# Last chunk: moving the scale store to the sync queue, and reordering the early gather and the PSUM sum that forms the first expert unit

A Trainium2 kernel in raw Bass, reviewed for correctness before it was run.

## The reference

~~~python
import numpy as np
import jax
import jax.numpy as jnp
def _softmax(x, axis=-1):
    return jax.nn.softmax(x, axis=axis)
def _gelu(x):
    return jax.nn.gelu(x, approximate=True)
def _silu(x):
    return jax.nn.silu(x)
def _sigmoid(x):
    return jax.nn.sigmoid(x)
def _layernorm(x, axis=-1, eps=1e-05):
    m = jnp.mean(x, axis=axis, keepdims=True)
    v = jnp.var(x, axis=axis, keepdims=True)
    return (x - m) / jnp.sqrt(v + eps)
def _scatter_add(tgt, idx, src, axis=0):
    return tgt.at[idx].add(src)
def _segment_sum(src, seg, n):
    return jax.ops.segment_sum(src, seg, n)
kernel_name = 'mk_flamingo_gated_d1_seqx_r4_d6f9ee'
def setup_inputs(seed: int=0):
    np.random.seed(seed)
    _w = jnp.asarray
    def _rec_inputs():
        import jax
        import jax.numpy as jnp
        _rk = jax.random.key(seed)
        x = 7.22e-05 + 1 * jax.random.normal(jax.random.fold_in(_rk, 1), (16, 100, 512), jnp.float32)
        _lenS = 100 - jax.random.randint(jax.random.fold_in(_rk, 7), (16,), 0, max(1, 100 // 4) + 1, jnp.int32)
        _lenS2 = 361 - jax.random.randint(jax.random.fold_in(_rk, 8), (16,), 0, max(1, 361 // 4) + 1, jnp.int32)
        _ctx_512P = jax.random.normal(jax.random.fold_in(_rk, 11), (16, 16, 128), jnp.float32)
        _ctx_512c = jax.random.dirichlet(jax.random.fold_in(_rk, 511), 0.3 * jnp.ones((16,), jnp.float32), (16, 361))
        _ctx_512t = jnp.einsum('bsk,bkd->bsd', _ctx_512c, _ctx_512P)
        _ctx_512t = _ctx_512t * jax.lax.rsqrt(jnp.mean(jnp.square(_ctx_512t)) + 1e-12) * 0.953939
        ctx_512 = -0.000514642 + 1.00011 * (_ctx_512t + 0.3 * jax.random.normal(jax.random.fold_in(_rk, 611), (16, 361, 128), jnp.float32))
        _g = jax.random.normal(jax.random.fold_in(_rk, 9001), (2, 1), jnp.float32)
        _g = jnp.sign(_g) * jnp.maximum(jnp.abs(_g), 1.0) + (_g == 0) * 1.0
        g_xattn = _g[0]
        g_ffn = _g[1]
        return (x, ctx_512, g_xattn, g_ffn)
    x, ctx_512, g_xattn, g_ffn = _rec_inputs()
    def _L0_xattn_setup():
        import jax, jax.numpy as jnp
        import numpy as np
        B, S, H, NH, L = (2, 512, 512, 16, 128)
        HD = H // NH
        key = jax.random.key(seed)
        k1, k2, k3, k4, k5 = jax.random.split(key, 5)
        scale = 0.02
        return {'q': jax.random.normal(k1, (B, S, H), dtype=jnp.float32), 'latent_kv': jax.random.normal(k2, (B, S, L), dtype=jnp.float32), 'Wq': jax.random.normal(k3, (H, H), dtype=jnp.float32) * scale, 'Wkv_expand': jax.random.normal(k4, (2 * H, L), dtype=jnp.float32) * scale, 'Wout': jax.random.normal(k5, (H, H), dtype=jnp.float32) * scale}
    _L0_xattn_all = _L0_xattn_setup()
    _L0_xattn_in = {k: v for k, v in _L0_xattn_all.items() if k in ('Wq', 'Wkv_expand', 'Wout')}
    del _L0_xattn_all
    def _L0_ffn_setup():
        import jax, jax.numpy as jnp
        import numpy as np
        H, I, E = (512, 1024, 8)
        B, S = (2, 512)
        key = jax.random.key(seed)
        ks = jax.random.split(key, 5)
        scale = 0.02
        return {'hidden_states': jax.random.normal(ks[0], (B, S, H), dtype=jnp.float32), 'router_w': jax.random.normal(ks[1], (H, E), dtype=jnp.float32) * scale, 'gate_w': jax.random.normal(ks[2], (E, H, I), dtype=jnp.float32) * scale, 'up_w': jax.random.normal(ks[3], (E, H, I), dtype=jnp.float32) * scale, 'down_w': jax.random.normal(ks[4], (E, I, H), dtype=jnp.float32) * scale}
    _L0_ffn_all = _L0_ffn_setup()
    _L0_ffn_in = {k: v for k, v in _L0_ffn_all.items() if k in ('router_w', 'gate_w', 'up_w', 'down_w')}
    del _L0_ffn_all
    return {'x': x, 'ctx_512': ctx_512, 'g_xattn': g_xattn, 'g_ffn': g_ffn, 'L0_xattn_Wq': _L0_xattn_in['Wq'], 'L0_xattn_Wkv_expand': _L0_xattn_in['Wkv_expand'], 'L0_xattn_Wout': _L0_xattn_in['Wout'], 'L0_ffn_router_w': _L0_ffn_in['router_w'], 'L0_ffn_gate_w': _L0_ffn_in['gate_w'], 'L0_ffn_up_w': _L0_ffn_in['up_w'], 'L0_ffn_down_w': _L0_ffn_in['down_w']}
def reference(x, ctx_512, g_xattn, g_ffn, L0_xattn_Wq, L0_xattn_Wkv_expand, L0_xattn_Wout, L0_ffn_router_w, L0_ffn_gate_w, L0_ffn_up_w, L0_ffn_down_w):
    import jax
    import jax.numpy as jnp
    def _L0_xattn_ref(q, latent_kv, Wq, Wkv_expand, Wout):
        import jax, jax.numpy as jnp
        import numpy as np
        B, S, H, NH, L = (2, 512, 512, 16, 128)
        HD = H // NH
        b, sq, _ = q.shape
        sk = latent_kv.shape[1]
        qp = q @ Wq.T
        kv = latent_kv @ Wkv_expand.T
        k, v = jnp.split(kv, 2, axis=-1)
        qh = qp.reshape(b, sq, NH, HD).transpose(0, 2, 1, 3)
        kh = k.reshape(b, sk, NH, HD).transpose(0, 2, 1, 3)
        vh = v.reshape(b, sk, NH, HD).transpose(0, 2, 1, 3)
        inv_sqrt_d = 1.0 / jnp.sqrt(jnp.float32(HD))
        scores = jnp.einsum('bhqd,bhkd->bhqk', qh, kh) * inv_sqrt_d
        causal = jnp.tril(jnp.ones((sq, sk), dtype=bool))
        scores = jnp.where(causal, scores, jnp.finfo(scores.dtype).min)
        attn = jax.nn.softmax(scores, axis=-1)
        out = jnp.einsum('bhqk,bhkd->bhqd', attn, vh)
        out = out.transpose(0, 2, 1, 3).reshape(b, sq, H)
        return out @ Wout.T
    def _L0_ffn_ref(hidden_states, router_w, gate_w, up_w, down_w):
        import jax, jax.numpy as jnp
        import numpy as np
        H, I, E = (512, 1024, 8)
        B, S = (2, 512)
        hidden_shape = hidden_states.shape
        x = hidden_states.reshape(-1, hidden_shape[-1])
        route = jax.nn.sigmoid(x @ router_w)
        max_ind = jnp.argmax(route, axis=1)
        max_prob = jnp.take_along_axis(route, max_ind[:, None], axis=1)
        out = jnp.zeros_like(x)
        num_experts = gate_w.shape[0]
        for e in range(num_experts):
            mask = (max_ind == e)[:, None]
            h = jax.nn.silu(x @ gate_w[e]) * (x @ up_w[e])
            out = out + jnp.where(mask, h @ down_w[e], 0.0)
        out = out * max_prob
        return out.reshape(hidden_shape)
    x = x + jnp.tanh(g_xattn[0]) * _L0_xattn_ref(_layernorm(x, axis=-1), ctx_512, L0_xattn_Wq, L0_xattn_Wkv_expand, L0_xattn_Wout)
    x = x + jnp.tanh(g_ffn[0]) * _L0_ffn_ref(_layernorm(x, axis=-1), L0_ffn_router_w, L0_ffn_gate_w, L0_ffn_up_w, L0_ffn_down_w)
    return x
_drawn_inputs = setup_inputs
def setup_inputs(seed=0):
    import zlib
    import numpy as np
    out = dict(_drawn_inputs(seed))
    spreads = {}
    factors = {'L0_xattn_Wq': 27.611}
    for name, (base, spread) in spreads.items():
        noise = np.random.default_rng([zlib.crc32(name.encode()), seed]).standard_normal(out[name].shape)
        drawn = base * np.exp(spread * noise) if base else spread * noise
        out[name] = jnp.asarray(drawn.astype(out[name].dtype))
    for name, factor in factors.items():
        out[name] = (out[name] * factor).astype(out[name].dtype)
    return out
~~~

## The kernel before

This version passed the check below.

Parts that the change does not touch are left out, as marked.

~~~python
from contextlib import ExitStack
import concourse.bass as bass
from concourse import mybir
F32 = mybir.dt.float32
F32R = mybir.dt.float32r
BF16 = mybir.dt.bfloat16
I32 = mybir.dt.int32
ALU = mybir.AluOpType
ACT = mybir.ActivationFunctionType
AX = mybir.AxisListType
P = 128
BANK = 512
EPS = 1e-5
MASKED = -3.0e38
OUT_OF_BOUNDS = 1 << 20
class Signal:
    def __init__(self, sem, per, credit=0):
        self.sem, self.per, self.credit = sem, per, credit
    def after(self, turn, count):
        return turn * self.per + (self.credit + count)
class Chain:
    def __init__(self, eng, sem, per):
# ... lines 23 to 35 left out
def flamingo_block(nc, x, ctx, g_xattn, g_ffn, Wq, Wkv, Wout, router_w, gate_w, up_w, down_w, out):
    B, S, H = x.shape
    L = ctx.shape[2]
    E, _, I = gate_w.shape
    HD = 32
    NH = H // HD
    T = B * S
    KC = H // P
    CB = 4
    NCH = B // CB
    CT = CB * S
    HP = P // HD
    NT = CB * KC
    SCALE = HD ** -0.5
    CAP = 224
    TT = 2
    TR = CAP // TT
    BLOCKS = -(-T // CAP)
    SLOTS = BLOCKS * CAP
    MORE = E * (BLOCKS - 1)
    UNITS_MAX = E + (T - E) // CAP
    NJ = 4
    JW = I // NJ
    JC = JW // P
    DEEP = 3
    KEEP = 2 * HP
    XW = H + 8
# ... lines 63 to 67 left out
    x1_rows = nc.dram_tensor("x1_rows", [T, XW], F32, kind="Internal").ap()
    x2_rows = nc.dram_tensor("x2_rows", [T, H], F32, kind="Internal").ap()
    token_table = nc.dram_tensor("token_table", [E * SLOTS, 1], I32, kind="Internal").ap()
    unit_table = nc.dram_tensor("unit_table", [UNITS_MAX, 2], I32, kind="Internal").ap()
    st = ExitStack()
    with st:
        def sb(name, shape, dt):
            return st.enter_context(nc.sbuf_tensor(name, shape, dt))
        def sem(name):
            return st.enter_context(nc.semaphore(name))
# ... lines 78 to 169 left out
        banks = [st.enter_context(nc.psum_tensor(f"bank{i}", [P, BANK], F32)) for i in range(8)]
# ... lines 171 to 216 left out
        max_done = Signal(sem("max_done"), NT)
        exp_done = Signal(sem("exp_done"), NT, HP)
        inv_done = Signal(sem("inv_done"), NT)
        probs = Signal(sem("probs"), NT, HP)
        pT_ready = Signal(sem("pT_ready"), NT, DEEP)
        pT_copied = Signal(sem("pT_copied"), NT, NT)
        o_ready = Signal(sem("o_ready"), CB, 2)
        ao_hi_done = Signal(sem("ao_hi_done"), CB)
        ao_lo_done = Signal(sem("ao_lo_done"), CB)
        y_ready = Signal(sem("y_ready"), CB, 1)
        x1_done = Signal(sem("x1_done"), CB, 2)
        ln2_ready = Signal(sem("ln2_ready"), 1)
        x2_done = Signal(sem("x2_done"), CB)
        x2T_ready = Signal(sem("x2T_ready"), CB)
        x2T_copied = Signal(sem("x2T_copied"), CB)
        logits_ready = Signal(sem("logits_ready"), 1)
        ex_t_done = Signal(sem("ex_t_done"), 1)
        ex_ready = Signal(sem("ex_ready"), 1)
        ex_done = Signal(sem("ex_done"), 0)
        hot_done = Signal(sem("hot_done"), 1)
        rank_ready = Signal(sem("rank_ready"), 1)
        rank_used = Signal(sem("rank_used"), 1, 2)
        slots_done = Signal(sem("slots_done"), 1)
        x1_stored = Signal(sem("x1_stored"), 16, 16)
        x2_stored = Signal(sem("x2_stored"), 16, 16)
        tok_scattered = Signal(sem("tok_scattered"), 16 * (CB + 1), 16 * 3)
        dve_chain = sem("dve_chain")
        rows_known = sem("rows_known")
        wait_passed, pe_wait_passed = sem("wait_passed"), sem("pe_wait_passed")
        early_cleared, early_loaded, early_gathered = sem("early_cleared"), sem("early_loaded"), sem("early_gathered")
        mean_ready, router_centred, in_unit_done = sem("mean_ready"), sem("router_centred"), sem("in_unit_done")
        units_scattered = sem("units_scattered")
        units_loaded = sem("units_loaded")
        raw_loaded = [[Signal(sem(f"raw_loaded{w}_{s}"), 16 * NJ // 2) for s in range(2)] for w in range(3)]
        w_hi = [Signal(sem(f"w_hi{w}"), NJ) for w in range(3)]
        w_lo = [Signal(sem(f"w_lo{w}"), NJ, 2) for w in range(3)]
        gu_ready = Signal(sem("gu_ready"), NJ, 2)
        dn_done = Signal(sem("dn_done"), NJ, 2)
        y_done = Signal(sem("y_done"), TT - 1)
        silu_done = Signal(sem("silu_done"), NJ, 2)
        h_done = Signal(sem("h_done"), NJ, 2)
        h_hi_done = Signal(sem("h_hi_done"), NJ, 1)
        h_lo_done = Signal(sem("h_lo_done"), NJ, 1)
        idx_next_loaded = Signal(sem("idx_next_loaded"), 16)
        idx_now_loaded = Signal(sem("idx_now_loaded"), 16)
# ... lines 262 to 269 left out
        CONSTS = 21
        block = st.enter_context(nc.Block())
        @block.sync
        def _(sp):
# ... lines 274 to 283 left out
            def load_chunk(c):
                sp.wait_ge(xn_done.sem, xn_done.after(c, 0))
                sp.dma_start(xt[0:S], x_chunk[bass.ds(c, 1)].rearrange("c s i d -> (c s) i d")).then_inc(xt_loaded.sem, 16)
                sp.wait_ge(cT_ready.sem, cT_ready.after(c, 0))
                sp.dma_start(ctx_t[0:S], ctx_chunk[bass.ds(c, 1)].rearrange("c s i d -> (c s) i d")).then_inc(ctx_loaded.sem, 16)
            def load_residual(c, i):
                sp.wait_ge(x1_done.sem, x1_done.after(c, i - 1))
                sp.dma_start(xr[0:S, i % 2, :], xf[bass.ds(c * CT + i * S, S), :]).then_inc(xr_loaded[i % 2].sem, 16)
            def store_x1(c):
                sp.wait_ge(x1_done.sem, x1_done.after(c, CB))
                sp.dma_start(x1_rows[bass.ds(c * CT, CT), 0:H].rearrange("(i s) d -> s i d", s=S), x1[0:S, :, 0:H]
                             ).then_inc(x1_stored.sem, 16)
            def store_x2(c):
                sp.wait_ge(x2_done.sem, x2_done.after(c, CB))
                sp.dma_start(x2_rows[bass.ds(c * CT, CT), :].rearrange("(i s) d -> s i d", s=S), x2[0:S]).then_inc(x2_stored.sem, 16)
            def rows_of_chunk(c, load_next):
                load_residual(c, 2)
# ... lines 301 to 308 left out
            for i in range(2):
                load_residual(0, i)
            with sp.Fori(0, NCH - 2) as c:
                rows_of_chunk(c, True)
            rows_of_chunk(NCH - 2, False)
            def load_weights(e, u, j, w):
                s = j % 2
                part = slice(j * JW, (j + 1) * JW)
                src = (gate_w[bass.ds(e, 1), :, part], up_w[bass.ds(e, 1), :, part], down_w[bass.ds(e, 1), part, :])[w]
                sp.wait_ge(w_lo[w].sem, w_lo[w].after(u, j - 1))
                sp.dma_start(raw[:, s, w, :].rearrange("p (k n) -> p k n", k=KC if w < 2 else JC),
                             src.rearrange("e (k p) n -> p (e k) n", p=P)).then_inc(raw_loaded[w][s].sem, 16)
            def load_step(e, u, j):
                for w in range(3):
                    load_weights(e, u, j, w)
            for w in range(3):
                load_weights(0, 0, 0, w)
            load_weights(0, 0, 1, 0)
            load_residual(NCH - 1, 2)
            sp.wait_ge(s_ready.sem, s_ready.after(NCH, 0))
            for w in range(1, 3):
                load_weights(0, 0, 1, w)
            load_residual(NCH - 1, 3)
            sp.wait_ge(tok_scattered.sem, tok_scattered.after(NCH - 1, 0))
            sp.dma_start(idx_now[0:TR], token_table[0:CAP, :].rearrange("(p t) o -> p (t o)", p=TR)).then_inc(early_loaded, 16)
            store_x1(NCH - 1)
            store_x2(NCH - 1)
            for j in range(2, NJ):
                load_step(0, 0, j)
            sp.wait_ge(units_loaded, 16)
            sp.wait_ge(rows_known, 1)
            more = sp.value_load(more_units[0:1, 0:1], min_val=0, max_val=UNITS_MAX - E)
            with sp.Fori(1, more + E) as u:
                e = sp.value_load(units[0:1, bass.ds(u * 2, 1)], min_val=0, max_val=E - 1)
                for j in range(NJ):
                    load_step(e, u, j)
        @block.gpsimd
        def _(pool):
            for s in (xn_done, probs, unit_sent):
                pool.sem_inc(s.sem, s.credit)
            nc.gpsimd.memset(ident[:], 0.0).then_inc(consts, 1)
            nc.gpsimd.memset(eye[:], 0.0).then_inc(consts, 1)
            nc.gpsimd.memset(mask[:], 0.0).then_inc(consts, 1)
            nc.gpsimd.memset(before[:], 1.0).then_inc(consts, 1)
# ... lines 353 to 357 left out
            pool.wait_ge(consts, 9)
            nc.gpsimd.affine_select(out=ident[:], in_=ident[:], compare_op=ALU.not_equal, fill=1.0, base=0,
                                    pattern=[[-1, P]], channel_multiplier=1).then_inc(consts, 1)
            nc.gpsimd.affine_select(out=eye[:], in_=eye[:], compare_op=ALU.not_equal, fill=1.0, base=0,
# ... lines 362 to 368 left out
            nc.gpsimd.iota(rev_e[:], [[-1, E]], base=E, channel_multiplier=0,
                           allow_small_or_imprecise_dtypes=True).then_inc(consts, 1)
            nc.gpsimd.iota(next_slot[:], [[SLOTS, E]], base=0, channel_multiplier=0,
                           allow_small_or_imprecise_dtypes=True).then_inc(consts, 1)
            nc.gpsimd.iota(thr[:], [[SLOTS, E], [CAP, BLOCKS - 1]], base=CAP, channel_multiplier=0,
                           allow_small_or_imprecise_dtypes=True).then_inc(consts, 1)
            nc.gpsimd.iota(slot_of[:], [[1, TT], [TT, TR]], base=0, channel_multiplier=0,
                           allow_small_or_imprecise_dtypes=True).then_inc(consts, 1)
            nc.gpsimd.iota(tok_f[:], [[S, CB]], base=0, channel_multiplier=1,
                           allow_small_or_imprecise_dtypes=True).then_inc(consts, 1)
            nc.gpsimd.iota(first_rows[:, 0:1], [[0, 1]], base=0, channel_multiplier=1).then_inc(consts, 1)
            nc.gpsimd.iota(first_rows[:, 1:2], [[0, 1]], base=0, channel_multiplier=SLOTS).then_inc(consts, 1)
            pool.wait_ge(consts, CONSTS)
            nc.gpsimd.dma_start(token_table.rearrange("(p n) o -> p (n o)", p=P), empty[:]).then_inc(tok_scattered.sem, 16)
            nc.gpsimd.dma_start(unit_table[0:E, :], first_rows[:]).then_inc(tok_scattered.sem, 16)
            nc.gpsimd.dma_start(unit_table[E:UNITS_MAX, :], first_rows[0:UNITS_MAX - E, :]).then_inc(tok_scattered.sem, 16)
            def normalise(dst, src, ln, i):
                return nc.gpsimd.tensor_scalar(dst[0:S, i, :], src[0:S, i, 0:H], ln.rstd[0:S, i:i + 1],
# ... lines 387 to 403 left out
            def normalise_late(c):
                pool.wait_ge(ln2_ready.sem, ln2_ready.after(c, 3))
                pool.sem_inc(wait_passed, 1)
                normalise(x2, x1, norm2, CB - 1).then_inc(x2_done.sem, 1)
            def clear_early(c):
                pool.wait_ge(xT_ready.sem, xT_ready.after(c, CB))
                nc.gpsimd.memset(early[0:TR, 0:TT, :], 0.0).then_inc(early_cleared, 1)
            def gather_early(c):
                pool.wait_ge(early_cleared, 1)
# ... lines 413 to 415 left out
                for t in range(TT):
                    nc.gpsimd.indirect_dma_start(early[0:TR, t, :], None, x2_rows[0:T - CT, :],
                                                 bass.IndirectOffsetOnAxis(ap=idx_now[0:TR, t:t + 1], axis=0),
                                                 bounds_check=T - CT - 1, oob_is_err=False).then_inc(early_gathered, 16)
            def scatter_row(part, i):
                nc.gpsimd.indirect_dma_start(token_table, bass.IndirectOffsetOnAxis(ap=part.slot_i[0:S, i:i + 1], axis=0),
                                             part.tok_i[0:S, i:i + 1], None).then_inc(tok_scattered.sem, 16)
            def scatter_tokens(c, part):
                pool.wait_ge(slots_done.sem, slots_done.after(c, part.number + 1))
# ... lines 425 to 427 left out
            def scatter_token(c, part, i):
# ... lines 429 to 431 left out
                scatter_row(part, i)
            def store_scale(c, part):
                nc.gpsimd.dma_start(x1_rows[bass.ds(c * CT, CT), H:XW].rearrange("(i s) d -> s i d", s=S), part.scale[0:S]
                                    ).then_inc(tok_scattered.sem, 16)
            def attend(c, first):
                normalise_tokens(c + 1, 0)
# ... lines 438 to 454 left out
                scale_probs(c, 9)
                scale_probs(c, 10)
                scale_probs(c, 11)
                scale_probs(c, 12)
                scale_probs(c, 13)
                scale_probs(c, 14)
                scale_probs(c, 15)
                if not first:
                    scatter_tokens(c - 1, whole)
                    store_scale(c - 1, whole)
            def attend_last(c):
                scale_probs(c, 0)
                scale_probs(c, 1)
                scale_probs(c, 2)
                scale_probs(c, 3)
                scale_probs(c, 4)
                scale_probs(c, 5)
                scale_probs(c, 6)
                clear_early(c)
                scale_probs(c, 7)
                normalise_rows(c - 1, 0)
                normalise_rows(c - 1, 1)
                normalise_rows(c - 1, 2)
                normalise_rows(c - 1, 3)
                scale_probs(c, 8)
                scale_probs(c, 9)
                scale_probs(c, 10)
                scale_probs(c, 11)
                scale_probs(c, 12)
                scale_probs(c, 13)
                scatter_token(c - 1, whole, 0)
                scatter_token(c - 1, whole, 1)
                store_scale(c - 1, whole)
                scale_probs(c, 14)
                scale_probs(c, 15)
                scatter_token(c - 1, whole, 2)
                scatter_token(c - 1, whole, 3)
                gather_early(c)
                normalise_rows(c, 0)
                normalise_rows(c, 1)
                normalise_rows(c, 2)
                normalise_late(c)
            for i in range(CB):
                normalise_tokens(0, i)
            pool.wait_ge(small_loaded, 48)
            nc.gpsimd.tensor_copy(router_wide[:, :, 0:E], router[:]).then_inc(router_widened, 1)
            nc.gpsimd.memset(x1[:], 0.0).then_inc(x1_cleared, 1)
            pool.wait_ge(tok_scattered.sem, tok_scattered.after(0, 0))
            attend(0, True)
            with pool.Fori(0, NCH - 2) as c:
                attend(c + 1, False)
            attend_last(NCH - 1)
            def gather_tokens(u):
                for t in range(TT):
                    nc.gpsimd.indirect_dma_start(xg[0:TR, t, :], None, x2_rows,
                                                 bass.IndirectOffsetOnAxis(ap=idx_next[0:TR, t:t + 1], axis=0),
                                                 bounds_check=T - 1, oob_is_err=False).then_inc(xg_loaded.sem, 16)
            def gather_next(base, u):
                pool.wait_ge(g_lo_done.sem, g_lo_done.after(u, 0))
# ... lines 514 to 518 left out
            def gather_now(base, u):
# ... lines 520 to 523 left out
                for t in range(TT):
                    nc.gpsimd.indirect_dma_start(x1g[0:TR, t, :], None, x1_rows,
                                                 bass.IndirectOffsetOnAxis(ap=idx_now[0:TR, t:t + 1], axis=0),
                                                 bounds_check=T - 1, oob_is_err=False).then_inc(x1g_loaded.sem, 16)
            def send_rows(u):
                for t in range(TT):
                    pool.wait_ge(rows_done.sem, rows_done.after(u, t + 1))
                    pool.sem_inc(wait_passed, 1)
                    nc.gpsimd.indirect_dma_start(of, bass.IndirectOffsetOnAxis(ap=idx_now[0:TR, t:t + 1], axis=0),
                                                 rows[0:TR, t, :], None, bounds_check=T - 1,
                                                 oob_is_err=False).then_inc(rows_sent.sem, 16)
            def wait_sent(u):
                pool.wait_ge(rows_sent.sem, rows_sent.after(u, 16 * TT))
                pool.sem_inc(unit_sent.sem, 1)
            def first_slot(u):
                return pool.value_load(units[0:1, bass.ds(u * 2 + 1, 1)], min_val=0, max_val=slot_max)
            slot_max = E * SLOTS - CAP
            scatter_tokens(NCH - 1, last_parts[0])
            pool.wait_ge(rows_known, 1)
            nc.gpsimd.indirect_dma_start(unit_table, bass.IndirectOffsetOnAxis(ap=u_slot[0:MORE, :], axis=0),
                                         unit_row[0:MORE, :], None, bounds_check=UNITS_MAX - 1,
                                         oob_is_err=False).then_inc(units_scattered, 16)
            scatter_tokens(NCH - 1, last_parts[1])
            pool.wait_ge(units_scattered, 16)
            nc.gpsimd.dma_start(units[:], unit_table.rearrange("(a u) w -> a (u w)", a=1)).then_inc(units_loaded, 16)
            store_scale(NCH - 1, last_parts[1])
            pool.wait_ge(x1_stored.sem, x1_stored.after(NCH, 0))
            pool.wait_ge(x2_stored.sem, x2_stored.after(NCH, 0))
            pool.wait_ge(tok_scattered.sem, tok_scattered.after(NCH, 0))
            pool.wait_ge(units_loaded, 16)
            more = pool.value_load(more_units[0:1, 0:1], min_val=0, max_val=UNITS_MAX - E)
            gather_next(first_slot(1), 1)
            gather_now(0, 0)
            with pool.Fori(0, more + (E - 2)) as u:
                gather_next(first_slot(u + 2), u + 2)
                send_rows(u)
                wait_sent(u)
                gather_now(first_slot(u + 1), u + 1)
            last = more + (E - 1)
            send_rows(last - 1)
            wait_sent(last - 1)
            gather_now(first_slot(last), last)
            send_rows(last)
            wait_sent(last)
        @block.scalar
        def _(act):
            def copy(dst, src):
# ... lines 571 to 581 left out
            def split_context(c, bank=misc_b):
                act.wait_ge(cT_ready.sem, cT_ready.after(c, 1))
                copy(c_hi[:], bank[:, 0:CT]).then_inc(c_hi_done.sem, 1)
            def keep(c, t):
                act.wait_ge(kq_ready.sem, kq_ready.after(c, t + 1))
# ... lines 587 to 603 left out
            def exp_logits(c):
                act.wait_ge(logits_ready.sem, logits_ready.after(c, 1))
                nc.scalar.activation(ex_t[:], whole.logits, ACT.Exp, scale=-1.0).then_inc(ex_t_done.sem, 1)
            def exponentials(c, n):
                act.wait_ge(max_done.sem, max_done.after(c, n + 1))
# ... lines 609 to 746 left out
            def step(u, j):
# ... lines 748 to 752 left out
                act.wait_ge(dn_done.sem, dn_done.after(u, j - 1))
                copy(h_hi[:, j % 2, :, 0:CAP], h_f).then_inc(h_hi_done.sem, 1)
                split(u, j, 2)
            step(0, 0)
# ... lines 757 to 776 left out
        def _(dve):
            PER_CHUNK = 54
# ... lines 779 to 809 left out
            NORM_STEPS = 16
# ... lines 811 to 827 left out
            def split_context(c, bank=misc_b):
                dve.wait_ge(c_hi_done.sem, c_hi_done.after(c, 1))
                lo_part(c_lo[:], bank[:, 0:CT], c_hi[:]).then_inc(c_lo_done.sem, 1)
            def residual(c, i):
                dve.wait_ge(y_ready.sem, y_ready.after(c, i + 1))
# ... lines 833 to 849 left out
            def choose(c, part, k):
                b, n = part.batches, part.count
                add = chain.add
                if k == 0:
                    if part is whole:
                        dve.wait_ge(ex_ready.sem, ex_ready.after(c, 1))
                    else:
                        dve.wait_ge(ex_done.sem, ex_done.after(c, part.number + 1))
                    add(nc.vector.tensor_scalar(ex[0:S, b], part.chosen_from if part is whole else ex[0:S, b], 1.0, None, ALU.add))
                elif k == 1:
                    add(nc.vector.reciprocal(sig[0:S, b], ex[0:S, b]))
                elif k == 2:
                    add(nc.vector.tensor_reduce(prob[0:S, b], sig[0:S, b], AX.X, ALU.max))
                elif k == 3:
                    add(nc.vector.tensor_tensor(cand[0:S, b], sig[0:S, b], prob[0:S, b].unsqueeze(2).to_broadcast([S, n, E]), ALU.is_equal))
                elif k == 4:
                    add(nc.vector.tensor_tensor(cand[0:S, b], cand[0:S, b], rev_e[0:S].unsqueeze(1).to_broadcast([S, n, E]), ALU.mult))
                elif k == 5:
                    add(nc.vector.tensor_reduce(best[0:S, b], cand[0:S, b], AX.X, ALU.max))
                elif k == 6:
                    nc.vector.tensor_tensor(hot[0:S, b], cand[0:S, b], best[0:S, b].unsqueeze(2).to_broadcast([S, n, E]), ALU.is_equal
                                            ).then_inc(hot_done.sem, 1)
                elif k == 7:
                    if part is whole:
                        dve.wait_ge(tok_scattered.sem, tok_scattered.after(c, 0))
                    add(nc.vector.tensor_scalar(part.scale[0:S, b], prob[0:S, b].unsqueeze(2).to_broadcast([S, n, XW - H]),
                                                tanh_f[0:S, 0:1], None, ALU.mult))
                elif k == 8:
                    add(nc.vector.tensor_copy(part.tok_i[0:S, b], tok_f[0:S, b]))
                else:
                    add(nc.vector.tensor_scalar(tok_f[0:S, b], tok_f[0:S, b], float(CT), None, ALU.add))
            CHOOSE_STEPS = 10
            def place(c, part, k):
                b, n = part.batches, part.count
                add = chain.add
                if k == 0:
                    dve.wait_ge(rank_ready.sem, rank_ready.after(c, part.number + 1))
                    add(nc.vector.tensor_tensor(pos[0:S, b], part.rank, next_slot[0:S].unsqueeze(1).to_broadcast([S, n, E]), ALU.add))
                elif k == 1:
                    add(nc.vector.tensor_tensor(pos[0:S, b], pos[0:S, b], hot[0:S, b], ALU.mult))
                elif k == 2:
                    add(nc.vector.tensor_reduce(slot_f[0:S, b], pos[0:S, b], AX.X, ALU.add))
                elif k == 3:
# ... lines 893 to 898 left out
            PLACE_STEPS = 6
# ... lines 900 to 990 left out
            def split_first(h):
                dve.wait_ge(g_hi_done.sem, g_hi_done.after(0, h + 1))
                lo_part(x_lo[:, 2 * h:2 * h + 2, 0:CAP], first_b[h][:, 0:2 * CAP].rearrange("p (k s) -> p k s", k=2),
                        x_hi[:, 2 * h:2 * h + 2, 0:CAP]).then_inc(g_lo_done.sem, 1)
            def row_max(c, n):
                if n % HP == 0:
                    dve.wait_ge(s_ready.sem, s_ready.after(c, n // HP + 1))
                nc.vector.tensor_reduce(nmx[0:S, n % HP], score_b[n % HP][0:S, 0:KC * S].rearrange("p (h s) -> p h s", h=KC),
                                        AX.X, ALU.max, negate=True).then_inc(max_done.sem, 1)
            def inverse(c, n):
                dve.wait_ge(exp_done.sem, exp_done.after(c, n + 1))
                dve.wait_ge(probs.sem, probs.after(c, n + 1 - HP))
                nc.vector.reciprocal(inv[0:S, n % HP], tot[0:S, n % HP]).then_inc(inv_done.sem, 1)
            def keep_turned(c, n):
                dve.wait_ge(pT_ready.sem, pT_ready.after(c, n + 1))
                dve.wait_ge(o_ready.sem, o_ready.after(c, n // HP - 1))
                nc.vector.tensor_copy(pT[0:S, n % KEEP], turn_b[n % 2][0:S, 0:KC * S].rearrange("p (h s) -> p h s", h=KC)
                                      ).then_inc(pT_copied.sem, 1)
            def tokens_norm(c, quarter):
                if quarter == 0:
# ... lines 1011 to 1228 left out
            def split_tokens(u):
                for t in range(TT):
                    dve.wait_ge(g_hi_done.sem, g_hi_done.after(u, t + 1))
                    lo_part(x_lo[:, :, t * TR:(t + 1) * TR], xT_b[t][:, 0:KC * TR].rearrange("p (k s) -> p k s", k=KC),
                            x_hi[:, :, t * TR:(t + 1) * TR]).then_inc(g_lo_done.sem, 1)
            def step(u, j):
                dve.wait_ge(silu_done.sem, silu_done.after(u, j + 1))
# ... lines 1236 to 1239 left out
                dve.wait_ge(h_hi_done.sem, h_hi_done.after(u, j + 1))
                lo_part(h_lo[:, j % 2, :, 0:CAP], h_f, h_hi[:, j % 2, :, 0:CAP]).then_inc(h_lo_done.sem, 1)
                split(u, j, 2)
            def finish(u):
                dve.wait_ge(x1g_loaded.sem, x1g_loaded.after(u, 16 * TT))
                dve.wait_ge(unit_sent.sem, unit_sent.after(u, 0))
                for t in range(TT):
# ... lines 1247 to 1250 left out
                    nc.vector.scalar_tensor_tensor(out=rows[0:TR, t, :], in0=y_b[t][0:TR, :], scalar=x1g[0:TR, t, H:H + 1],
                                                   in1=x1g[0:TR, t, 0:H], op0=ALU.mult, op1=ALU.add).then_inc(rows_done.sem, 1)
            step(0, 0)
            dve.wait_ge(units_loaded, 16)
# ... lines 1255 to 1274 left out
        def _(pe):
# ... lines 1276 to 1282 left out
            def turn_weights(n):
# ... lines 1284 to 1294 left out
                ins.then_inc(w_turned, 1)
            def turn_chunk(c, i, bank=misc_b, first=False):
                pe.wait_ge(xn_done.sem, xn_done.after(c, i + 1))
                if first:
# ... lines 1299 to 1314 left out
            def keys_or_queries(c, t):
                m, bank = t // 2, score_b[t % HP][:, 0:CT]
                if t < HP:
                    pe.wait_ge(exp_done.sem, exp_done.after(c - 1, NT + t - HP + 1))
                else:
                    pe.wait_ge(kq_done.sem, kq_done.after(c, t - HP + 1))
# ... lines 1321 to 1329 left out
            def values(c, i):
                if i == 0:
                    pe.wait_ge(pT_copied.sem, pT_copied.after(c, -1))
                elif i == 1:
                    pe.wait_ge(x1_done.sem, x1_done.after(c, 0))
# ... lines 1335 to 1337 left out
                three((out_b if i else turn_b[0])[0:S, :], (c_hi[:, r], c_lo[:, r]), (wkv_hi[:, H:2 * H], wkv_lo[:, H:2 * H]),
                      True, True).then_inc(v_ready.sem, 1)
            def mask_scores(c, n):
                i, r = n // HP, n % HP
# ... lines 1342 to 1357 left out
            def turn_probs(c, n):
# ... lines 1359 to 1361 left out
                elif n == 1:
                    pe.wait_ge(pT_copied.sem, pT_copied.after(c, 0))
                else:
                    pe.wait_ge(pT_copied.sem, pT_copied.after(c, n - 1))
                for h in range(HP):
                    ins = nc.tensor.transpose(turn_b[n % 2][0:S, h * S:(h + 1) * S], pn[0:S, n % DEEP, h, :], ident[0:S, 0:S])
                ins.then_inc(pT_ready.sem, 1)
            def weigh(c, i):
                pe.wait_ge(pT_copied.sem, pT_copied.after(c, HP * (i + 1)))
                if i == 0:
                    pe.wait_ge(v_done.sem, v_done.after(c, CB))
# ... lines 1373 to 1406 left out
            def turn_logits(c):
                pe.wait_ge(ex_t_done.sem, ex_t_done.after(c, 1))
                pe.sem_inc(pe_wait_passed, 1)
                nc.tensor.transpose(whole.turned, ex_t[:], ident[:]).then_inc(ex_ready.sem, 1)
            def rank(c, part):
                pe.wait_ge(hot_done.sem, hot_done.after(c, part.number + 1))
# ... lines 1413 to 1422 left out
            def router_mean(c):
                pe.wait_ge(rank_used.sem, rank_used.after(c - 1, 0))
                for k in range(KC):
                    ins = nc.tensor.matmul(router_mean_b, mean_of[:], router[:, k, :], start=k == 0, stop=k == KC - 1,
                                           skip_group_check=True)
                ins.then_inc(mean_ready, 1)
            def turn_row(c, i):
                pe.wait_ge(x1_done.sem, x1_done.after(c, i + 1))
                if i:
                    pe.wait_ge(x2T_copied.sem, x2T_copied.after(c, i))
                else:
                    pe.wait_ge(exp_done.sem, exp_done.after(c, NT - HP + 1))
                for k in range(KC):
                    ins = nc.tensor.transpose(row_b[:, k * S:(k + 1) * S], x1[0:S, i, k * P:(k + 1) * P], ident[0:S, 0:S])
                ins.then_inc(x2T_ready.sem, 1)
            def route_row(c, i):
                pe.wait_ge(x2T_copied.sem, x2T_copied.after(c, i + 1))
                part = last_parts[0] if i < last_parts[0].stop else last_parts[1]
                if i == 0:
                    pe.wait_ge(router_centred, 1)
                    pe.wait_ge(exp_done.sem, exp_done.after(c, NT - HP + 2))
                elif i == CB - 1:
                    pe.wait_ge(exp_done.sem, exp_done.after(c, NT))
                for k in range(KC):
                    ins = nc.tensor.matmul(part.ex_b[i], x2T[:, k, i * S:(i + 1) * S], router_c[:, k, :],
                                           start=k == 0, stop=k == KC - 1, skip_group_check=True)
                ins.then_inc(logits_ready.sem, 1)
            def turn_early(c):
                pe.wait_ge(early_gathered, 16 * TT)
                pe.wait_ge(pT_copied.sem, pT_copied.after(c, NT))
                for t in range(TT):
                    for k in range(KC):
                        col = k % 2 * CAP + t * TR
                        nc.tensor.matmul(first_b[k // 2][:, col:col + TR], early[0:TR, t, k * P:(k + 1) * P], ident[0:TR, 0:TR],
                                         start=k % 2 == 0 and t == 0, stop=False, is_transpose=True, skip_group_check=True)
            def gather_late(c, i):
                pe.wait_ge(in_unit_done, 1 if i < last_parts[0].stop else 2)
                pe.wait_ge(x2_done.sem, x2_done.after(c, i + 1))
                for k in range(KC):
                    col = k % 2 * CAP
                    ins = nc.tensor.matmul(first_b[k // 2][:, col:col + CAP], x2[0:S, i, k * P:(k + 1) * P],
                                           in_unit[0:S, i].rearrange("p t q -> p (t q)"), start=False, stop=i == CB - 1,
                                           skip_group_check=True)
                    if i == CB - 1 and k % 2 == 1:
                        ins.then_inc(gT_ready.sem, 1)
            def attend(c, first):
                mask_scores(c, 1)
                mask_scores(c, 2)
                mask_scores(c, 0)
                mask_scores(c, 3)
                scores(c, 0)
                if not first:
                    project(c - 1, 2)
                if first:
                    pe.wait_ge(w_lo_done, 10)
                turn_chunk(c + 1, 0)
                turn_probs(c, 0)
                if not first:
                    weigh(c - 1, 3)
                mask_scores(c, 5)
                mask_scores(c, 4)
# ... lines 1484 to 1548 left out
            def attend_last(c):
# ... lines 1550 to 1597 left out
                project(c, 1)
                rank(c - 1, whole)
                turn_row(c, 0)
                weigh(c, 2)
                turn_probs(c, 12)
                turn_probs(c, 13)
                project(c, 2)
                route_row(c, 0)
                turn_probs(c, 14)
                turn_row(c, 1)
                turn_probs(c, 15)
                weigh(c, 3)
                turn_row(c, 2)
                route_row(c, 1)
                route_row(c, 2)
                project(c, 3)
                rank(c, last_parts[0])
                turn_row(c, 3)
                route_row(c, 3)
                turn_early(c)
                gather_late(c, 0)
                gather_late(c, 1)
                rank(c, last_parts[1])
                gather_late(c, 2)
                gather_late(c, 3)
            for n in range(6):
                turn_weights(n)
            turn_context(0, first_context_b)
            for i in range(CB):
                turn_chunk(0, i, first_token_b[i], True)
            pe.wait_ge(small_loaded, 48)
            pe.wait_ge(router_widened, 1)
            for t in range(2 * KC):
                keys_or_queries(0, t)
                if t == 0:
                    for n in range(6, 10):
                        turn_weights(n)
            pe.wait_ge(w_lo_done, 7)
            values(0, 0)
            attend(0, True)
            with pe.Fori(0, NCH - 2) as c:
                attend(c + 1, False)
            attend_last(NCH - 1)
            def turn_tokens(u):
                pe.wait_ge(xg_loaded.sem, xg_loaded.after(u, 16 * TT))
                pe.wait_ge(g_lo_done.sem, g_lo_done.after(u, 0))
                for t in range(TT):
                    for k in range(KC):
                        ins = nc.tensor.transpose(xT_b[t][:, k * TR:(k + 1) * TR], xg[0:TR, t, k * P:(k + 1) * P], ident[0:TR, 0:TR])
                    ins.then_inc(gT_ready.sem, 1)
            def gate_up(u, j):
# ... lines 1649 to 1698 left out
_INS = ["x", "ctx_512", "g_xattn", "g_ffn", "L0_xattn_Wq", "L0_xattn_Wkv_expand", "L0_xattn_Wout", "L0_ffn_router_w",
        "L0_ffn_gate_w", "L0_ffn_up_w", "L0_ffn_down_w"]
def kernel(**inputs):
# ... lines 1702 to 1706 left out
    for name in _INS:
        a = np.ascontiguousarray(inputs[name])
        arrays[f"in_{name}"] = a
        args.append(nc.dram_tensor(f"in_{name}", a.shape, mybir.dt.from_np(a.dtype), kind="ExternalInput").ap())
    out = nc.dram_tensor("out_x", inputs["x"].shape, F32, kind="ExternalOutput").ap()
# ... lines 1712 to 1715 left out
~~~

## The change

The change shortens the tail of the attention phase, where the GpSimd queue is busy with probability scaling and token scatters. The chunk NCH-2 scale store moves from GpSimd to SP under its own semaphore, and the early token-table load waits only for that chunk's four scatters. On TensorE the late rows are summed first and open the PSUM group. The early rows are then added through identity matmuls in two halves, so the array has work while the early gather is still landing.

~~~diff
--- before.py
+++ after.py
@@ -239,8 +239,9 @@
         slots_done = Signal(sem("slots_done"), 1)
         x1_stored = Signal(sem("x1_stored"), 16, 16)
         x2_stored = Signal(sem("x2_stored"), 16, 16)
         tok_scattered = Signal(sem("tok_scattered"), 16 * (CB + 1), 16 * 3)
+        scale_stored = sem("scale_stored")
         dve_chain = sem("dve_chain")
         rows_known = sem("rows_known")
         wait_passed, pe_wait_passed = sem("wait_passed"), sem("pe_wait_passed")
         early_cleared, early_loaded, early_gathered = sem("early_cleared"), sem("early_loaded"), sem("early_gathered")
@@ -328,10 +329,12 @@
             sp.wait_ge(s_ready.sem, s_ready.after(NCH, 0))
             for w in range(1, 3):
                 load_weights(0, 0, 1, w)
             load_residual(NCH - 1, 3)
-            sp.wait_ge(tok_scattered.sem, tok_scattered.after(NCH - 1, 0))
+            sp.wait_ge(tok_scattered.sem, tok_scattered.after(NCH - 2, 16 * CB))
             sp.dma_start(idx_now[0:TR], token_table[0:CAP, :].rearrange("(p t) o -> p (t o)", p=TR)).then_inc(early_loaded, 16)
+            sp.dma_start(x1_rows[bass.ds((NCH - 2) * CT, CT), H:XW].rearrange("(i s) d -> s i d", s=S), whole.scale[0:S]
+                         ).then_inc(scale_stored, 16)
             store_x1(NCH - 1)
             store_x2(NCH - 1)
             for j in range(2, NJ):
                 load_step(0, 0, j)
@@ -469,9 +472,8 @@
                 scale_probs(c, 3)
                 scale_probs(c, 4)
                 scale_probs(c, 5)
                 scale_probs(c, 6)
-                clear_early(c)
                 scale_probs(c, 7)
                 normalise_rows(c - 1, 0)
                 normalise_rows(c - 1, 1)
                 normalise_rows(c - 1, 2)
@@ -479,13 +481,13 @@
                 scale_probs(c, 8)
                 scale_probs(c, 9)
                 scale_probs(c, 10)
                 scale_probs(c, 11)
+                clear_early(c)
                 scale_probs(c, 12)
                 scale_probs(c, 13)
                 scatter_token(c - 1, whole, 0)
                 scatter_token(c - 1, whole, 1)
-                store_scale(c - 1, whole)
                 scale_probs(c, 14)
                 scale_probs(c, 15)
                 scatter_token(c - 1, whole, 2)
                 scatter_token(c - 1, whole, 3)
@@ -548,9 +550,9 @@
             nc.gpsimd.dma_start(units[:], unit_table.rearrange("(a u) w -> a (u w)", a=1)).then_inc(units_loaded, 16)
             store_scale(NCH - 1, last_parts[1])
             pool.wait_ge(x1_stored.sem, x1_stored.after(NCH, 0))
             pool.wait_ge(x2_stored.sem, x2_stored.after(NCH, 0))
-            pool.wait_ge(tok_scattered.sem, tok_scattered.after(NCH, 0))
+            pool.wait_ge(tok_scattered.sem, tok_scattered.after(NCH, -16))
             pool.wait_ge(units_loaded, 16)
             more = pool.value_load(more_units[0:1, 0:1], min_val=0, max_val=UNITS_MAX - E)
             gather_next(first_slot(1), 1)
             gather_now(0, 0)
@@ -870,9 +872,13 @@
                     nc.vector.tensor_tensor(hot[0:S, b], cand[0:S, b], best[0:S, b].unsqueeze(2).to_broadcast([S, n, E]), ALU.is_equal
                                             ).then_inc(hot_done.sem, 1)
                 elif k == 7:
                     if part is whole:
-                        dve.wait_ge(tok_scattered.sem, tok_scattered.after(c, 0))
+                        if part is whole:
+                            dve.wait_ge(tok_scattered.sem, tok_scattered.after(c, 0))
+                        else:
+                            dve.wait_ge(tok_scattered.sem, tok_scattered.after(c - 1, 16 * CB))
+                            dve.wait_ge(scale_stored, 16)
                     add(nc.vector.tensor_scalar(part.scale[0:S, b], prob[0:S, b].unsqueeze(2).to_broadcast([S, n, XW - H]),
                                                 tanh_f[0:S, 0:1], None, ALU.mult))
                 elif k == 8:
                     add(nc.vector.tensor_copy(part.tok_i[0:S, b], tok_f[0:S, b]))
@@ -1446,24 +1452,25 @@
                 for k in range(KC):
                     ins = nc.tensor.matmul(part.ex_b[i], x2T[:, k, i * S:(i + 1) * S], router_c[:, k, :],
                                            start=k == 0, stop=k == KC - 1, skip_group_check=True)
                 ins.then_inc(logits_ready.sem, 1)
-            def turn_early(c):
-                pe.wait_ge(early_gathered, 16 * TT)
-                pe.wait_ge(pT_copied.sem, pT_copied.after(c, NT))
-                for t in range(TT):
-                    for k in range(KC):
-                        col = k % 2 * CAP + t * TR
-                        nc.tensor.matmul(first_b[k // 2][:, col:col + TR], early[0:TR, t, k * P:(k + 1) * P], ident[0:TR, 0:TR],
-                                         start=k % 2 == 0 and t == 0, stop=False, is_transpose=True, skip_group_check=True)
+            def turn_early(c, t):
+                if t == 0:
+                    pe.wait_ge(early_gathered, 16 * TT)
+                for k in range(KC):
+                    col = k % 2 * CAP + t * TR
+                    nc.tensor.matmul(first_b[k // 2][:, col:col + TR], early[0:TR, t, k * P:(k + 1) * P], ident[0:TR, 0:TR],
+                                     start=False, stop=False, skip_group_check=True)
             def gather_late(c, i):
                 pe.wait_ge(in_unit_done, 1 if i < last_parts[0].stop else 2)
                 pe.wait_ge(x2_done.sem, x2_done.after(c, i + 1))
+                if i == 0:
+                    pe.wait_ge(pT_copied.sem, pT_copied.after(c, NT))
                 for k in range(KC):
                     col = k % 2 * CAP
                     ins = nc.tensor.matmul(first_b[k // 2][:, col:col + CAP], x2[0:S, i, k * P:(k + 1) * P],
-                                           in_unit[0:S, i].rearrange("p t q -> p (t q)"), start=False, stop=i == CB - 1,
-                                           skip_group_check=True)
+                                           in_unit[0:S, i].rearrange("p t q -> p (t q)"), start=i == 0 and k % 2 == 0,
+                                           stop=i == CB - 1, skip_group_check=True)
                     if i == CB - 1 and k % 2 == 1:
                         ins.then_inc(gT_ready.sem, 1)
             def attend(c, first):
                 mask_scores(c, 1)
@@ -1613,13 +1620,14 @@
                 project(c, 3)
                 rank(c, last_parts[0])
                 turn_row(c, 3)
                 route_row(c, 3)
-                turn_early(c)
                 gather_late(c, 0)
                 gather_late(c, 1)
+                gather_late(c, 2)
+                turn_early(c, 0)
                 rank(c, last_parts[1])
-                gather_late(c, 2)
+                turn_early(c, 1)
                 gather_late(c, 3)
             for n in range(6):
                 turn_weights(n)
             turn_context(0, first_context_b)
~~~

## The check

The check is the build for the chip, then a run in the instruction-level simulator with its race detector on. The run must end, and the outputs must be finite and agree with the reference within bounds. The ways it can end:

A. it passes
B. a data race: two accesses to the same memory (SBUF, PSUM or DRAM) that nothing orders, a PSUM bank conflict among them
C. a semaphore race: a wait that different increments can meet, or an increment or clear that is not ordered with a wait and can change what the wait sees
D. deadlock or hang: instructions wait on each other for ever, whether the build finds the cycle, the simulator stops, or the run times out
E. NaN or inf turns up in an output or on the way
F. wrong values: finite, but they differ from the reference by more than the check allows
G. a read of memory that was never written or still holds another tile's data, or an access out of bounds
H. the build refuses the kernel: no space, an operand or instruction that the hardware rules do not allow, or a check of the builder such as low-precision accumulation
I. the chip stops the program with an error

## The review, before the run

Constants: B=16, CB=4, so NCH=4. S=100, CT=400, CAP=224, TT=2, TR=112. `tok_scattered` has per 80 and credit 48.

**Counts on `tok_scattered`.** The three initial DMAs give 48. Chunks 0 and 1 add 80 each, for 208. Chunk 2 now adds only its four scatters, for 272. The SP wait `after(NCH - 2, 16 * CB)` is 48+160+64 = 272, which is exact. Chunk 3 adds 64+16, for 352, and `after(NCH, -16)` is 320+48-16 = 352. Chunk 3's scatters follow `gather_early` in GpSimd order. That should be held by `early_loaded` (the line is not shown), so they cannot meet the SP wait early. DVE's waits for c=0..2 (48, 128, 208) are unchanged.

**Source of the moved store.** DVE writes `whole.scale` before `slots_done`. GpSimd waits on `slots_done` before each scatter, and SP waits for all four scatters, so the SP read is ordered after the write. The last parts already skipped the `choose` wait in the passing version, so their `scale` and `tok_i` must be separate buffers. No later writer of `whole.scale` appears.

**Destination of the moved store: the least trusted place.** SP writes `x1_rows[bass.ds((NCH - 2) * CT, CT), H:XW]` and signals `scale_stored`. The reader is `gather_now`, whose indirect DMA takes all of `x1_rows` on the GpSimd queue. `finish` then uses column H as the row scale.

Previously `tok_scattered.after(NCH, 0)` covered this store. Now 16 is subtracted, and GpSimd waits only on `x1_stored`, `x2_stored`, `tok_scattered` and `units_loaded`.

The only wait on `scale_stored` is in `choose`, k == 7, in the `else` of an inner `if part is whole`. That inner test sits inside an outer `if part is whole`, so the `else` is never emitted. Had it been emitted for the last parts, order would have passed from DVE through `slots_done` to GpSimd. As written, no engine waits for the store.

What remains is that `store_x1(NCH - 1)` follows on the same SP queue and its semaphore is awaited. The Trainium skill's DMA page says completion is not FIFO per issuing engine and makes the completion semaphore the ordering tool. This kernel follows that elsewhere. It keeps `xr_loaded` and `raw_loaded` per slot, and waits on `units_scattered` between two DMAs of one queue. A detector that works by semaphores sees an unordered DRAM write and read. In simulated time the store should land long before the gather, so the values would probably be right.

**PSUM group.** `gather_late(c, 0)` now opens each bank with `start=i == 0 and k % 2 == 0`. k=0 clears bank `first_b[0]` and writes columns 0:224. k=1 finds clear bits and overwrites 224:448. `first_b[1]` goes the same way with k=2 and k=3. Every later matmul, `turn_early` included, adds onto written columns. `gather_late(c, 3)` is still last and carries `gT_ready`. The `pT_copied.after(c, NT)` wait moved to the new first writer, so the bank handover is kept.

**Deadlock on TensorE.** `gather_late(c, 2)` now precedes `rank(c, last_parts[1])`. It would hang if row 2 belonged to part 1. `route_row` takes a new bank wait only at i=0 and i=CB-1, which implies part 0 holds rows 0 to 2. Of `in_unit_done`, row 2 then needs only 1, from the earlier `rank(c, last_parts[0])`. `early_gathered` needs only GpSimd and SP work that does not depend on these matmuls.

**Numerics and uninitialised reads.** An ordinary matmul would turn 0 × NaN into NaN, but `early` is cleared before the gather, so skipped rows are zero. The identity product keeps the rows, and the 112×112 shapes match.

**Moved clear.** `clear_early` still precedes `gather_early`, which waits on `early_cleared`. Delaying it only lengthens the time after `xT_ready`.

**Build.** The SP store has the same access pattern as `store_scale`, with F32 on both sides. One extra semaphore should fit.

Chances: A 0.32, B 0.56, C 0.03, D 0.04, E 0.01, F 0.02, G 0.01, H 0.01, I 0.00.

Forecast: B

## The result

The version failed with a semaphore race.

~~~text
SemaphoreRace: The program ends on core 0 but no engine of the core is ordered after these semaphore increments. Wait for each on core 0 before the program ends (a plain Pool drain also waits for Pool's own DMAs):
  semaphore $154 scale_stored: SP (I-190) (incremented it to 16)
~~~

## The repair

A later version passed the same check. Against the failing version:

~~~diff
--- before.py
+++ after.py
@@ -546,18 +546,19 @@
                                          unit_row[0:MORE, :], None, bounds_check=UNITS_MAX - 1,
                                          oob_is_err=False).then_inc(units_scattered, 16)
             scatter_tokens(NCH - 1, last_parts[1])
             pool.wait_ge(units_scattered, 16)
             nc.gpsimd.dma_start(units[:], unit_table.rearrange("(a u) w -> a (u w)", a=1)).then_inc(units_loaded, 16)
             store_scale(NCH - 1, last_parts[1])
             pool.wait_ge(x1_stored.sem, x1_stored.after(NCH, 0))
             pool.wait_ge(x2_stored.sem, x2_stored.after(NCH, 0))
             pool.wait_ge(tok_scattered.sem, tok_scattered.after(NCH, -16))
+            pool.wait_ge(scale_stored, 16)
             pool.wait_ge(units_loaded, 16)
             more = pool.value_load(more_units[0:1, 0:1], min_val=0, max_val=UNITS_MAX - E)
             gather_next(first_slot(1), 1)
             gather_now(0, 0)
             with pool.Fori(0, more + (E - 2)) as u:
                 gather_next(first_slot(u + 2), u + 2)
                 send_rows(u)
                 wait_sent(u)
                 gather_now(first_slot(u + 1), u + 1)
@@ -867,23 +868,19 @@
                 elif k == 4:
                     add(nc.vector.tensor_tensor(cand[0:S, b], cand[0:S, b], rev_e[0:S].unsqueeze(1).to_broadcast([S, n, E]), ALU.mult))
                 elif k == 5:
                     add(nc.vector.tensor_reduce(best[0:S, b], cand[0:S, b], AX.X, ALU.max))
                 elif k == 6:
                     nc.vector.tensor_tensor(hot[0:S, b], cand[0:S, b], best[0:S, b].unsqueeze(2).to_broadcast([S, n, E]), ALU.is_equal
                                             ).then_inc(hot_done.sem, 1)
                 elif k == 7:
                     if part is whole:
-                        if part is whole:
-                            dve.wait_ge(tok_scattered.sem, tok_scattered.after(c, 0))
-                        else:
-                            dve.wait_ge(tok_scattered.sem, tok_scattered.after(c - 1, 16 * CB))
-                            dve.wait_ge(scale_stored, 16)
+                        dve.wait_ge(tok_scattered.sem, tok_scattered.after(c, 0))
                     add(nc.vector.tensor_scalar(part.scale[0:S, b], prob[0:S, b].unsqueeze(2).to_broadcast([S, n, XW - H]),
                                                 tanh_f[0:S, 0:1], None, ALU.mult))
                 elif k == 8:
                     add(nc.vector.tensor_copy(part.tok_i[0:S, b], tok_f[0:S, b]))
                 else:
                     add(nc.vector.tensor_scalar(tok_f[0:S, b], tok_f[0:S, b], float(CT), None, ALU.add))
             CHOOSE_STEPS = 10
             def place(c, part, k):
                 b, n = part.batches, part.count
~~~

## Which parts matter

Each of these was run through the same check:

- only the part of the repair at lines 555 to 555 (from `pool.wait_ge(units_loaded, 16)`) of the failing version: passed the check
- only the part of the repair at lines 876 to 880 (from `if part is whole:`) of the failing version: failed with a semaphore race, as before

## Why

**The fault.** The change adds one semaphore, `scale_stored = sem("scale_stored")`, and one increment of it. On the sync queue, the `dma_start` that writes `x1_rows[bass.ds((NCH - 2) * CT, CT), H:XW]` ends in `.then_inc(scale_stored, 16)`. That line stands outside every loop, so the semaphore reaches 16 once. This is the `SP (I-190) (incremented it to 16)` of the message, since the code increments this semaphore nowhere else.

The only wait on it is written in `choose`, under `k == 7`:

`if part is whole:` encloses a second `if part is whole:`, whose `else:` holds `dve.wait_ge(scale_stored, 16)`.

Both tests are decided in Python while the program is built. Inside the outer test the inner one is always true, so the `else` is never traced and no engine receives a wait.

**How the message comes about.** SP issues the store, then `store_x1(NCH - 1)`, `store_x2(NCH - 1)` and the weight loads. None of these waits on `scale_stored`. GpSimd waits on `x1_stored`, `x2_stored`, `tok_scattered` and `units_loaded`, then gathers and sends rows to the end. The program therefore ends with the store's completion increment ordered before no instruction of any engine. The checker reports exactly that.

The version before did not have this gap. The store was made by `store_scale(c - 1, whole)` and counted on `tok_scattered`. GpSimd waited for `tok_scattered.after(NCH, 0)`, which is 4·80 + 48 = 368, the total with that store included. The change takes the store's 16 out of the count. The wait becomes `after(NCH, -16)`, 352, and 48 + 80 + 80 + 64 + 80 = 352 is the new total. The subtraction is correct, but no emitted wait on `scale_stored` took its place.

**The repair.** `pool.wait_ge(scale_stored, 16)` before `pool.wait_ge(units_loaded, 16)` removes the fault. With that line alone the version passed. It does more than silence the end-of-program test. It stands before `gather_now(0, 0)`, and GpSimd issues every gather of `x1_rows`, so the scale columns are ordered before each read that feeds `scalar=x1g[0:TR, t, H:H + 1]` in `finish`.

Flattening the nested test in `choose` is cleanup. It removes code that was never emitted, and with that part alone the version failed as before.

The reordered PSUM sum, the moved `clear_early`, the SP wait at 272 and the `-16` stayed in place in the passing single-part run, so none of them is the cause.

**What is not settled.** The message names only the semaphore, not the bytes of `x1_rows`. The evidence does not show whether the detector counted the store and the gathers as unordered and reported the semaphore first. It may instead have taken them as ordered through the later, awaited `store_x1`. Whether values would have agreed with the end-of-program test switched off is not run.

## On a chip

Harm is possible in principle, because nothing waits for the scale store itself, and a gather that came too early would read whatever column H held before as the row scale. It is unlikely here. The Trainium skill's DMA page says a completion increment lands only after earlier writes from the same SDMA engine, and `store_x1(NCH - 1)`, which is awaited, follows on the same queue with the same 100-partition shape, so by that page's rule both would use the same 10 engines. This is inference from that page and the code, not run.

## The review in hindsight

The review named the cause and chose another letter. It found that the inner `else` "is never emitted" and wrote "As written, no engine waits for the store", then gave B 0.56 and C 0.03.

The choice of B rests on "A detector that works by semaphores sees an unordered DRAM write and read." It assumed that the pair on `x1_rows` would be reported, and it did not ask what a checker says of a semaphore that is incremented and never waited on. The code showed that directly: `scale_stored` has one `then_inc` and no emitted wait, so no engine is ordered after its increment, whatever happens to the data.

The DRAM argument was also not worked through. The review cited that completion is not FIFO per issuing engine. It did not count the engines of the scale store and of `store_x1(NCH - 1)`. Both move 100 partitions through `rearrange("(i s) d -> s i d", s=S)` on the same queue, and the second is awaited, which, if the checker follows that page's rule, makes the data pair a weaker candidate than the orphan increment.

The counts of 272 and 352 were right, and the single-part run bears out that the reordered PSUM sum and the moved clear were sound.

## What to carry to other kernels

When a transfer moves to another queue with its own semaphore, list for that semaphore every increment and every wait that is really emitted, and check that some engine is ordered after the last increment before the program ends. Read Python conditions around a wait as build-time choices: a wait in a branch that cannot be taken does not exist. When a count on a shared semaphore is lowered, find the wait that takes over the ordering it used to give, and check that every reader is ordered after it.
